# A change to a kernel

A Trainium2 kernel in raw Bass. Each change is traced through the code before it is run; then its result is given, and at the end why.

## The inputs

The reference program's inputs, by name, type and shape:

~~~text
x: float32 [64, 64, 256]
ctx_512: float32 [64, 64, 64]
L0_attn_Wq: float32 [16, 256, 16]
L0_attn_bq: float32 [16, 16]
L0_attn_Wk: float32 [4, 256, 16]
L0_attn_bk: float32 [4, 16]
L0_attn_Wv: float32 [4, 256, 16]
L0_attn_bv: float32 [4, 16]
L0_xattn_Wc: float32 [256, 256]
L0_xattn_bc: float32 [256]
L0_ffn_gate_weight: float32 [64, 256]
L0_ffn_Wg: float32 [64, 176, 256]
L0_ffn_Wu: float32 [64, 176, 256]
L0_ffn_Wd: float32 [64, 256, 176]
L0_ffn_Sg: float32 [352, 256]
L0_ffn_Su: float32 [352, 256]
L0_ffn_Sd: float32 [256, 352]
~~~

## The kernel

This version passes the check below. Parts that the changes do not touch are left out, as marked.

~~~python
import concourse.bass as bass
from concourse import mybir
from contextlib import ExitStack
F32 = mybir.dt.float32
BF16 = mybir.dt.bfloat16
I32 = mybir.dt.int32
U32 = mybir.dt.uint32
ALU = mybir.AluOpType
ACT = mybir.ActivationFunctionType
AX = mybir.AxisListType
B, S, E = 64, 64, 256
H, G, D = 16, 4, 16
NT = B * S // 128
GT = 4
NG = NT // GT
GB = 2 * GT
TOK = 128 * GT
# ... lines 18 to 27 left out
NE, M = 64, 176
MH = M // 2
MS = 352
NGRP, TOPG, TOPK = 8, 3, 6
CAP = 96
EB = 8
NOKEY = float(2 ** 20)
def due(value):
    return not isinstance(value, int) or value > 0
def ready(eng, value):
    return value if isinstance(value, int) else eng.to_reg(value)
def first(i):
    return isinstance(i, int) and i == 0
def before(i):
    return None if first(i) else i - 1
def unrolled(body, n):
    for i in range(n):
        body(i, i < n - 1)
def steps(eng, body, apart=1, n=NG):
    for i in range(apart):
        body(i, True)
    with eng.Fori(apart, n - 1) as i:
        body(i, True)
    body(n - 1, False)
# ... lines 52 to 72 left out
def weight_rows(g):
    h = 1 - (g - NG) // (NG // 2)
    return slice(NE * h, NE * (h + 1))
# ... lines 76 to 84 left out
def routed(g):
    return NG <= g < 2 * NG
# ... lines 87 to 124 left out
def attention_phase(nc, ctx, mem, w):
    def sem(name):
        return ctx.enter_context(nc.semaphore(f"a_{name}"))
    X, ident, ident_bf, mask, half_pow, zeros = (mem[k] for k in ("X", "ident", "ident_bf", "mask", "half_pow", "zeros"))
    xh, xhT, qT, kT, kbd, vT, vbd, ET, E_, mx, mv, st, rstd, nmr, rc, att, oT = (
        mem[k] for k in ("xh", "xhT", "qT", "kT", "kbd", "vT", "vbd", "ET", "E", "mx", "amv", "ast", "arstd", "nmr",
                         "rc", "att", "oT"))
    Sc, O, banks = mem["Sc"], mem["O"], mem["ring"]
    xnT, gate, desc, logT, lg, m4, r4, sc, gs, gs2, g8, gm, tmp, tmp2, t8, wa, rmv, rst, rrstd, rnmr = (
        mem[k] for k in ("xnT", "gate", "desc", "logT", "lg", "m4", "r4", "sc", "gs", "gs2", "g8", "gm", "tmp",
                         "tmp2", "t8", "wa", "rmv", "rst", "rrstd", "rnmr"))
    s_in, s_x0, s_x, s_ctx, n_in, n_x = (w[k] for k in ("s_in", "s_x0", "s_x", "s_ctx", "n_in", "n_x"))
# ... lines 137 to 159 left out
    s_zd = sem("dram_zeroed")
# ... lines 161 to 163 left out
    s_rve = sem("route_vareps")
    s_rpw = sem("route_power")
# ... lines 166 to 171 stand in the diff
    s_ex = sem("logit_exp")
    s_sm = sem("softmax_step")
# ... lines 174 to 177 left out
    s_wa = sem("weights")
# ... lines 179 to 190 left out
    with nc.Block() as block:
        @block.sync
        def _(sp):
# ... lines 194 to 219 left out
                for h in range(2):
                    sp.dma_start(w["ctx2"][64 * h:64 * (h + 1), i % 2], ctx_keys[i]).then_inc(s_c2[i % 2], 16)
# ... lines 222 to 228 stand in the diff
            for g in range(2 * NG):
                if g == 1:
# ... lines 231 to 249 stand in the diff
            def empty_bank(name):
                if ring.emptied(name):
# ... lines 252 to 267 left out
            def keys(g):
# ... lines 269 to 361 left out
            def logits(g):
                out = empty_bank(("LP", g))
                pe.wait_ge(*saved(("XN1", g)))
                for c in range(2):
                    last = nc.tensor.matmul(out[0:NE, :], gate[:, c, :], xnT[:, c, TOK * (g - NG):TOK * (g - NG + 1)],
                                            start=c == 0, stop=c == 1)
                last.then_inc(s_fill, 1)
# ... lines 369 to 507 left out
            def logits(g):
                name = ("LP", g)
                act.wait_ge(s_fill, ring.filled(name))
                if g >= NG + 1:
                    act.wait_ge(s_fill, ring.filled(("LT", g - 1)))
                nc.scalar.copy(logT[:], bank(name)[0:NE, :]).then_inc(s_act, 1)
# ... lines 514 to 585 left out
        def _(dve):
# ... lines 587 to 639 left out
            def logits(g):
                i, name = g - NG, ("LT", g)
                dve.wait_ge(s_fill, ring.filled(name))
                lt = bank(name)[:, 0:GT * NE].rearrange("p (t e) -> p t e", e=NE)
                nc.vector.reduce_max(m4[:], lt, AX.X).then_inc(s_m4, 1)
                dve.wait_ge(s_m4, i + 1)
                nc.vector.tensor_tensor(lg[:], lt, m4[:].unsqueeze(2).to_broadcast([128, GT, NE]),
                                        ALU.subtract).then_inc(s_dve, 1)
# ... lines 648 to 670 left out
            def experts(g):
# ... lines 672 to 679 left out
                    nc.vector.match_replace(tmp2[:, t, :], t8[:, t, :], tmp[:, t, :], -1.0).then_inc(s_te, 1)
# ... lines 681 to 686 stand in the diff
                dve.wait_ge(s_fill, ring.filled(name))
                dve.wait_ge(s_wk, i + 1)
                nc.vector.scalar_tensor_tensor(out=mem["keys"][key_rows(g), half_cols(g)], in0=desc[key_rows(g), :],
                                               scalar=float(TOK * i), in1=bank(name)[key_rows(g), :],
                                               op0=ALU.subtract, op1=ALU.mult).then_inc(s_dve, 1)
# ... lines 692 to 724 left out
        def _(pool):
# ... lines 726 to 750 left out
            def keep(g):
                i = g - NG
                pool.wait_ge(s_gm, 5 * (i + 1))
                nc.gpsimd.tensor_tensor(tmp[:].rearrange("p t (g e) -> p (t g) e", e=NE // NGRP),
                                        lg[:].rearrange("p t (g e) -> p (t g) e", e=NE // NGRP),
                                        gm[:].unsqueeze(2).to_broadcast([128, GT * NGRP, NE // NGRP]),
                                        ALU.mult).then_inc(s_kept, 1)
                pool.wait_ge(s_kept, i + 1)
                nc.gpsimd.tensor_tensor(sc[:], tmp[:], r4[:].unsqueeze(2).to_broadcast([128, GT, NE]),
                                        ALU.mult).then_inc(s_scaled, 1)
            def weigh(g):
# ... lines 762 to 767 stand in the diff
                pool.wait_ge(s_att, m + 1)
                nc.gpsimd.tensor_tensor(X[:, m, :], X[:, m, :], att[:, m % 2, :], ALU.add).then_inc(s_res, 1)
# ... lines 770 to 792 left out
            for m in range(FIRST, LAST):
# ... lines 794 to 803 left out
                if m % 4 == 3 and routed((m - 11) // 4):
                    keep((m - 11) // 4)
                if m % 4 == 0 and routed((m - 12) // 4):
# ... lines 807 to 821 stand in the diff
    s_dn = sem("down")
    s_sh = sem("down_saved")
    s_add = sem("added")
    s_top = sem("top")
    s_cut = sem("cut")
    s_merge = sem("halves_merged")
# ... lines 828 to 918 stand in the diff
                nc.vector.match_replace(kw[:], top2[:, 8 * r:8 * r + 8], src[:], 0.0).then_inc(s_cut, 1)
            dve.wait_ge(s_nz, 2)
            nc.vector.tensor_reduce(lastk[:, 3:4], nz[:], AX.X, ALU.min).then_inc(s_cut, 1)
            nc.vector.tensor_copy(both[NE:128, 0:CAP], top2[0:NE, :]).then_inc(s_merge, 1)
            nc.vector.tensor_copy(both[NE:128, CAP:2 * CAP], top2[NE:128, :]).then_inc(s_merge, 1)
            dve.wait_ge(s_cut, CAP // 8 + 1)
# ... lines 925 to 931 stand in the diff
                nc.vector.match_replace(both[NE:128, :], top[NE:128, 8 * r:8 * r + 8], both[NE:128, :],
                                        0.0).then_inc(s_mcut, 1)
            dve.wait_ge(s_mcut, CAP // 8)
            nc.vector.tensor_copy(thr[NE:128, :], top[NE:128, CAP - 2:CAP - 1]).then_inc(s_thr, 1)
            nc.vector.tensor_copy(thr[0:NE, :], top[NE:128, CAP - 2:CAP - 1]).then_inc(s_thr, 1)
# ... lines 937 to 946 left out
            nc.vector.scalar_tensor_tensor(out=mark[NE:128, :], in0=top[NE:128, :], scalar=-1.0,
                                           in1=mark[NE:128, :], op0=ALU.mult, op1=ALU.add).then_inc(s_mcut, 1)
            nc.vector.tensor_tensor(lastk[NE:128, 2:3], lastk[NE:128, 0:1], lastk[NE:128, 1:2],
                                    ALU.add).then_inc(s_mcut, 1)
            dve.wait_ge(s_mcut, CAP // 8 + 2)
            nc.vector.tensor_scalar(tokf[NE:128, 0:CAP - 1], mark[NE:128, 0:CAP - 1], float(NT * 128), None, ALU.add)
# ... lines 953 to 1181 stand in the diff
    X, wt, lastsb, y0, y1 = (mem[k] for k in ("X", "wt", "lastsb", "y0", "y1"))
    P = mem["banks"]
    s_last = sem("lasts")
# ... lines 1185 to 1188 left out
    s_x = sem("result")
    s_out = sem("stored")
    sums = [y[0:NT * 128, :].rearrange("(g t p) e -> g p t e", p=128, t=GT) for y in w["sums"]]
    out = w["out"].rearrange("(g t p) e -> g p t e", p=128, t=GT)
    with nc.Block() as block:
        @block.sync
        def _(sp):
            for h in range(2):
                sp.dma_start(lastsb[NE * h:NE * (h + 1), :], w["lasts"]).then_inc(s_last, 16)
            for g in range(NG):
                sp.dma_start(y0[:, GT * g:GT * (g + 1), :], sums[0][g]).then_inc(s_y[g], 16)
                sp.dma_start(y1[:, GT * g:GT * (g + 1), :], sums[1][g]).then_inc(s_y[g], 16)
        @block.scalar
        def _(act):
            for g in range(NG):
                act.wait_ge(s_x, g + 1)
                act.dma_start(out[g], X[:, GT * g:GT * (g + 1), :]).then_inc(s_out, 16)
            act.wait_ge(s_out, 16 * NG)
        @block.tensor
        def _(pe):
            pe.wait_ge(s_last, 32)
            for b in range(2 * NG):
                if b >= 8:
                    pe.wait_ge(s_xo, b - 7)
                for t in range(2):
                    at = 256 * (b % NG) + 128 * t
                    rows = weight_rows(NG + b // 2)
                    last = nc.tensor.matmul(P[b % 8][:, E * t:E * (t + 1)], wt[rows, at:at + 128], lastsb[rows, :],
                                            start=True, stop=True)
                last.then_inc(s_ov, 1)
        @block.gpsimd
        def _(pool):
            for g in range(NG):
                rows = slice(GT * g, GT * (g + 1))
                pool.wait_ge(s_y[g], 32)
                nc.gpsimd.tensor_tensor(y0[:, rows, :], y0[:, rows, :], y1[:, rows, :], ALU.add).then_inc(s_sum, 1)
        @block.vector
        def _(dve):
# ... lines 1227 to 1232 left out
            for g in range(NG):
# ... lines 1234 to 1238 left out
                rows = slice(GT * g, GT * (g + 1))
                nc.vector.tensor_tensor(X[:, rows, :], X[:, rows, :], y0[:, rows, :], ALU.add).then_inc(s_x, 1)
def decoder_layer(nc, x, ctx_rows, wq, bq, wk, bk, wv, bv, wc, bc, gate, sgu, sd, wgu, wd, out):
    ctx = ExitStack()
    with ctx:
        def sb(name, shape, dt=F32):
            return stack[-1].enter_context(nc.sbuf_tensor(name, shape, dt))
# ... lines 1246 to 1252 stand in the diff
        mem["X"] = sb("X", [128, NT, E])
        mem["ident"] = sb("ident", [128, 128])
# ... lines 1255 to 1258 left out
        w = dict(gate=gate, x=x, ctx=ctx_rows, wq=wq, bq=bq, wk=wk, bk=bk, wv=wv, bv=bv, wc=wc, bc=bc, rows=rows_d,
# ... lines 1260 to 1272 stand in the diff
                            ("wa", [128, 2, GT, 2 * NE]), ("rmv", [128, 2, GT, 2]), ("rst", [128, GT, 6]),
                            ("rrstd", [128, 2, GT]), ("rnmr", [128, 2, GT])):
            mem[name] = sb(name, shape)
        mem["zeros"] = zeros = sb("zeros", [128, E + NE])
# ... lines 1277 to 1284 left out
        mem["xhT"] = sb("xhT", [128, 2, 2, TOK])
# ... lines 1286 to 1291 left out
        mem["E"] = sb("E", [128, 2, H * S])
# ... lines 1293 to 1311 left out
        w["s_in"] = ctx.enter_context(nc.semaphore("inputs"))
        w["s_x0"] = ctx.enter_context(nc.semaphore("x_first"))
        w["s_x"] = ctx.enter_context(nc.semaphore("x_rest"))
        w["s_ctx"] = ctx.enter_context(nc.semaphore("ctx"))
        w["n_in"], w["n_x"] = 16 * 6, 16 * (NG - 1)
        s_half = ctx.enter_context(nc.semaphore("const_half"))
        with nc.Block() as block:
# ... lines 1319 to 1336 left out
            def _(dve):
                for h in range(2):
                    nc.vector.memset(mem["halfmask"][64 * h:64 * (h + 1), h:h + 1], 1.0)
                    nc.vector.memset(mem["halfmask"][64 * h:64 * (h + 1), 1 - h:2 - h], 0.0)
                nc.vector.memset(mem["kbd"][0][:], 0.0)
                nc.vector.memset(zeros[:], 0.0)
                dve.wait_ge(s_const, 1)
                nc.vector.tensor_copy(mem["ident_bf"][:], mem["ident"][:]).then_inc(s_vconst, 1)
            @block.sync
            def _(sp):
# ... lines 1347 to 1358 left out
        mem["tokens"] = sb("tokens", [CAP, NE], I32)
        w["sgu_sb"] = sb("sgu_sb", [128, 2, 2 * MS])
        w["sd_sb"] = sb("sd_sb", [128, 3, E])
        w["wgu_sb"] = sb("wgu_sb", [128, EB, 8 * MH])
        w["wd_sb"] = sb("wd_sb", [MH, EB, 2 * E])
        w["s_w"] = [ctx.enter_context(nc.semaphore(f"expert_weights{j}")) for j in range(EB)]
# ... lines 1365 to 1367 left out
        with nc.Block() as block:
            @block.sync
            def _(sp):
                sp.dma_start(w["sgu_sb"][:], sgu.rearrange("(c p) n -> p c n", p=128)).then_inc(w["s_moe_in"], 16)
                sp.dma_start(w["sd_sb"][:, 0:2, :], sd[0:256].rearrange("(c p) n -> p c n", p=128)).then_inc(w["s_moe_in"], 16)
                sp.dma_start(w["sd_sb"][0:MS - 256, 2, :], sd[256:MS]).then_inc(w["s_moe_in"], 16)
# ... lines 1374 to 1426 stand in the diff
        final_phase(nc, ctx, mem, w)
def kernel(**inputs):
# ... lines 1429 to 1434 left out
    up = np.concatenate([a["ffn_Wg"], a["ffn_Wu"]], axis=1)
# ... lines 1436 to 1461 left out
~~~

## The check

Each version is built for the chip and then run in the instruction-level simulator with its race detector on. The run must end, and the outputs must be finite and agree with the reference within bounds. A version can fail by a data race, a semaphore race, a deadlock, NaN or inf, wrong values, a read of memory that it has not written, or a refusal by the build. The simulator fills memory that was never written with NaN and refuses most reads of bytes that still belong to an earlier tile. The race detector takes semaphore waits and drains, with what follows from them, as order. Queue order serves between TensorE's matmuls and transposes, except in the row-tile case below; on another engine it does not order a compute instruction's write after an earlier compute instruction's read, whatever the distance. It also counts as data races, when nothing orders them, two engines on one PSUM bank and 32-partition quadrant, reads included; two matmuls from different row tiles of one tiling mode into one bank and quadrant; and two Pool instructions in which different Q7 cores both read or both write the same 16 partitions, the cores being counted from each operand's start partition. A wait on an engine's compute instruction covers its earlier compute instructions. Most reads of SBUF or PSUM bytes last written under another tensor's name are refused, padding included.

## Change 1, to the kernel above

~~~diff
--- before.py
+++ after.py
@@ -166,6 +166,7 @@
     s_rrs = sem("route_rstd")
     s_xn = sem("route_ln_out")
     s_row = [sem(f"rows_stored{k}") for k in range(2)]
+    s_wst = [sem(f"weights_stored{k}") for k in range(2)]
     s_kept = sem("kept_scores")
     s_scaled = sem("scaled_scores")
     s_m4 = sem("logit_max")
@@ -222,7 +223,10 @@
             rows = w["rows"][0:NT * 128, :].rearrange("(g t p) e -> g p t e", p=128, t=GT)
             def store_rows(g):
                 sp.wait_ge(s_xn, GT * (g - NG + 1))
-                sp.dma_start(rows[g - NG], xhT[:, g % 2].rearrange("p c (a e) -> p (c a) e", e=E)).then_inc(s_row[g % 2], 16)
+                sp.dma_start(rows[g - NG, :, :, 0:E], xhT[:, g % 2].rearrange("p c (a e) -> p (c a) e", e=E)).then_inc(s_row[g % 2], 16)
+            def store_weights(g):
+                sp.wait_ge(s_wa, g - NG + 1)
+                sp.dma_start(rows[g - NG, :, :, E:E + NE], wa[:, g % 2, :, weight_rows(g)]).then_inc(s_wst[g % 2], 16)
             x_rows = w["x"].rearrange("(n p) e -> p n e", p=128)
             for g in range(1, NG):
                 sp.dma_start(X[:, g * GT:(g + 1) * GT, :], x_rows[:, g * GT:(g + 1) * GT, :]).then_inc(s_x, 16)
@@ -231,19 +235,24 @@
                     sp.wait_ge(s_clr, 1)
                 if routed(g - 3):
                     store_rows(g - 3)
+                if routed(g - 5):
+                    store_weights(g - 5)
                 if NG - 1 <= g < 2 * NG - 1:
                     load_ctx(g - NG + 1)
                 block_keys(g)
                 if g == 1:
                     late_inputs()
-                    sp.dma_start(w["rows"][NT * 128:, :], zeros[0:CAP, 0:E]).then_inc(s_zd, 16)
+                    sp.dma_start(w["rows"][NT * 128:, :], zeros[0:CAP, 0:E + NE]).then_inc(s_zd, 16)
                 if 2 <= g <= NG + 1:
                     zero_rows(g - 2)
-            for g in range(2 * NG, 2 * NG + 3):
+            for g in range(2 * NG, 2 * NG + 5):
                 if routed(g - 3):
                     store_rows(g - 3)
+                if routed(g - 5):
+                    store_weights(g - 5)
             for k in range(2):
                 sp.wait_ge(s_row[k], 16 * NG // 2)
+                sp.wait_ge(s_wst[k], 16 * NG // 2)
             sp.wait_ge(s_zd, (2 * NG + 1) * 16)
         @block.tensor
         def _(pe):
@@ -681,6 +690,7 @@
                 dve.wait_ge(s_te, 5 * i + 4)
                 if i >= 2:
                     dve.wait_ge(s_fill, ring.filled(("WP", g - 2)))
+                    dve.wait_ge(s_wst[g % 2], 16 * (i // 2))
                 nc.vector.tensor_scalar(wa[:, g % 2, :, key_rows(g)], tmp2[:], 0.0, None, ALU.is_lt).then_inc(s_te, 1)
             def keys(g):
                 i, name = g - NG, ("WP", g)
@@ -762,6 +772,8 @@
                 i = g - NG
                 pool.wait_ge(s_scaled, i + 1)
                 pool.wait_ge(s_te, 5 * (i + 1))
+                if i >= 2:
+                    pool.wait_ge(s_wst[g % 2], 16 * (i // 2))
                 nc.gpsimd.tensor_tensor(wa[:, g % 2, :, weight_rows(g)], sc[:], wa[:, g % 2, :, key_rows(g)],
                                         ALU.mult).then_inc(s_wa, 1)
             def residual(m):
@@ -807,15 +819,32 @@
                     weigh((m - 12) // 4)
                 if 0 <= m - 1 < NT:
                     residual(m - 1)
-def shared_phase(nc, ctx, mem, w):
+GE = 5
+def late_pieces():
+    out = []
+    for g in range(GE, NG):
+        out += [("U", g, u) for u in range(6)] + [("D", g, t) for t in range(GT)]
+    return out
+def moe_phase(nc, ctx, mem, w):
     def sem(name):
-        return ctx.enter_context(nc.semaphore(f"h_{name}"))
+        return ctx.enter_context(nc.semaphore(f"m_{name}"))
     X, ident, xnT, key, wt, kw, nz, top2, both, thr, top, tokf, slot, mark, lastk, sg, su, hT, sh, tokens = (
-        mem[k] for k in ("X", "ident", "xnT", "keys", "wt", "kw", "nz", "top2", "both", "thr", "top", "tokf", "slot", "mark", "lastk", "sg", "su", "hT",
-                         "sh", "tokens"))
+        mem[k] for k in ("X", "ident", "xnT", "keys", "wt", "kw", "nz", "top2", "both", "thr", "top", "tokf", "slot",
+                         "mark", "lastk", "sg", "su", "hT", "sh", "tokens"))
+    xg, xT, sil, hid, wcol, own, lastone = (mem[k] for k in ("xg", "xT", "sil", "hid", "wcol", "own", "lastone"))
+    outs = nz[0:CAP, :].rearrange("p (j e) -> p j e", e=E)
     P = mem["banks"]
-    sgu, sd = w["sgu_sb"], w["sd_sb"]
+    sgu, sd, wgu, wd = w["sgu_sb"], w["sd_sb"], w["wgu_sb"], w["wd_sb"]
+    s_w = w["s_w"]
     MC = [(0, 128), (128, 128), (256, MS - 256)]
+    XP, GP, DP = P[0:2], P[2:4], P[4:6]
+    LATE = late_pieces()
+    LU = {(g, u): k for k, (kind, g, u) in enumerate(LATE) if kind == "U"}
+    LD = {(g, t): k for k, (kind, g, t) in enumerate(LATE) if kind == "D"}
+    AHEAD = 8
+    def at_slot(e):
+        k = AHEAD + e // 2
+        return k if e % 2 == 0 and k < len(LATE) else None
     s_up = sem("up")
     s_sil = sem("silu")
     s_hid = sem("hidden")
@@ -828,91 +857,269 @@
     s_mcut = sem("merge_cut")
     s_nz = sem("keys_or_none")
     s_thr = sem("threshold")
-    s_lk = sem("last_key")
     s_tok = sem("token_step")
     s_tt = sem("tokens_t")
+    s_list = sem("tokens_ready")
     s_over = sem("over")
+    s_late = sem("late_filled")
+    s_lsil = sem("late_silu")
+    s_lhid = sem("late_hidden")
+    s_ladd = sem("late_added")
+    s_g = [sem(f"gathered{j}") for j in range(EB)]
+    s_x = sem("rows_t")
+    s_xe = sem("rows_t_saved")
+    s_wc = sem("slot_weights")
+    s_gu = sem("gate_up")
+    s_esil = sem("expert_silu")
+    s_h = sem("expert_hidden")
+    s_d = sem("expert_down")
+    s_o = sem("weighted")
+    s_s = [sem(f"added{k}") for k in range(2)]
+    s_l = [sem(f"last_stored{j}") for j in range(EB)]
+    def late_drained(k):
+        kind, g, n = LATE[k]
+        i = g - GE
+        if kind == "D":
+            return s_ladd, GT * i + n + 1
+        return (s_lsil if n % 2 == 0 else s_lhid), 3 * i + n // 2 + 1
     with nc.Block() as block:
+        @block.sync
+        def _(sp):
+            def store_last(e):
+                sp.wait_ge(s_o, e + 1)
+                sp.dma_start(w["lasts"][e:e + 1, :], outs[CAP - 1:CAP, e % EB, :]).then_inc(s_l[e % EB], 16)
+            for e in range(NE):
+                if e + EB < NE:
+                    sp.wait_ge(s_gu, e + 1)
+                    sp.dma_start(wgu[:, e % EB, :], w["wgu"][e + EB]).then_inc(s_w[e % EB], 16)
+                    sp.wait_ge(s_d, e + 1)
+                    sp.dma_start(wd[:, e % EB, :], w["wd"][e + EB]).then_inc(s_w[e % EB], 16)
+                if e >= 1:
+                    store_last(e - 1)
+            store_last(NE - 1)
+            for j in range(EB):
+                sp.wait_ge(s_l[j], 16 * (NE // EB))
         @block.tensor
         def _(pe):
-            def up(i):
+            def up(g, u, out):
+                c, k = u // 2, u % 2
+                m0, m = MC[c]
+                for e in range(2):
+                    last = nc.tensor.matmul(out[0:m, :], sgu[:, e, k * MS + m0:k * MS + m0 + m],
+                                            xnT[:, e, TOK * g:TOK * (g + 1)], start=e == 0, stop=e == 1)
+                return last
+            def down(t, out):
                 for c, (m0, m) in enumerate(MC):
-                    for k in range(2):
-                        u = 2 * c + k
-                        if not first(i):
-                            pe.wait_ge(s_sil, 6 * (i - 1) + u + 1)
-                        out = P[u]
-                        for e in range(2):
-                            last = nc.tensor.matmul(out[0:m, :], sgu[:, e, k * MS + m0:k * MS + m0 + m],
-                                                    xnT[:, e, bass.ds(TOK * i, TOK)], start=e == 0, stop=e == 1)
-                        last.then_inc(s_up, 1)
-            def down(i):
+                    last = nc.tensor.matmul(out, hT[0:m, c, 128 * t:128 * (t + 1)], sd[0:m, c, :],
+                                            start=c == 0, stop=c == 2)
+                return last
+            def early_up(g):
+                for u in range(6):
+                    if g >= 1:
+                        pe.wait_ge(s_sil, 6 * (g - 1) + u + 1)
+                    up(g, u, P[u]).then_inc(s_up, 1)
+            def early_down(g):
                 for b in range(2):
-                    if due(2 * i + b - 1):
-                        pe.wait_ge(s_sh, 2 * i + b - 1)
-                    pe.wait_ge(s_hid, 3 * (i + 1))
-                    for t in (2 * b, 2 * b + 1):
-                        for c, (m0, m) in enumerate(MC):
-                            last = nc.tensor.matmul(P[6 + b][:, E * (t % 2):E * (t % 2 + 1)],
-                                                    hT[0:m, c, 128 * t:128 * (t + 1)], sd[0:m, c, :],
-                                                    start=c == 0, stop=c == 2)
-                    last.then_inc(s_dn, 1)
+                    if g >= 1:
+                        pe.wait_ge(s_sh, 2 * (g - 1) + b + 1)
+                    pe.wait_ge(s_hid, 3 * (g + 1))
+                    down(2 * b, P[6 + b][:, 0:E])
+                    down(2 * b + 1, P[6 + b][:, E:2 * E]).then_inc(s_dn, 1)
+            def late(k):
+                kind, g, n = LATE[k]
+                out = P[6 + k % 2]
+                if k < 2:
+                    pe.wait_ge(s_sh, 2 * (GE - 1) + k + 1)
+                else:
+                    pe.wait_ge(*late_drained(k - 2))
+                if kind == "U":
+                    up(g, n, out).then_inc(s_late, 1)
+                else:
+                    pe.wait_ge(s_lhid, 3 * (g - GE + 1))
+                    down(n, out[:, 0:E]).then_inc(s_late, 1)
+            def rows_t(e):
+                j = e % EB
+                pe.wait_ge(s_g[j], 16 * (e // EB + 1))
+                if e >= 2:
+                    pe.wait_ge(s_xe, e - 1)
+                for c in range(2):
+                    last = nc.tensor.transpose(XP[e % 2][0:128, CAP * c:CAP * (c + 1)],
+                                               xg[:, j, 128 * c:128 * (c + 1)], ident[0:CAP, 0:CAP])
+                last.then_inc(s_x, 1)
+            def gate_up(e):
+                j = e % EB
+                pe.wait_ge(s_w[j], 32 * (e // EB + 1))
+                pe.wait_ge(s_xe, e + 1)
+                if e >= 2:
+                    pe.wait_ge(s_h, e - 1)
+                for u in range(4):
+                    for c in range(2):
+                        last = nc.tensor.matmul(GP[e % 2][0:MH, CAP * u:CAP * (u + 1)],
+                                                wgu[:, j, 4 * MH * c + MH * u:4 * MH * c + MH * (u + 1)],
+                                                xT[:, e % 2, c, :], start=c == 0, stop=c == 1)
+                last.then_inc(s_gu, 1)
+            def expert_down(e):
+                j = e % EB
+                pe.wait_ge(s_h, e + 1)
+                if e >= 2:
+                    pe.wait_ge(s_o, e - 1)
+                for u in range(2):
+                    last = nc.tensor.matmul(DP[e % 2][0:CAP, 0:E], hid[:, e % 2, u, :],
+                                            wd[:, j, E * u:E * (u + 1)], start=u == 0, stop=u == 1)
+                last.then_inc(s_d, 1)
             pe.wait_ge(w["s_moe_in"], w["n_moe_in"])
-            up(0)
-            def body(i, more):
-                if more:
-                    up(i + 1)
-                down(i)
-            steps(pe, body)
+            early_up(0)
+            for g in range(1, GE):
+                early_up(g)
+                early_down(g - 1)
+            pe.wait_ge(s_sil, 6 * (GE - 1) + 1)
             pe.wait_ge(s_tok, 6)
             nc.tensor.transpose(P[0][0:CAP, 0:NE], tokf[NE:128, :], ident[NE:128, NE:128]).then_inc(s_tt, 1)
+            early_down(GE - 1)
+            for k in range(AHEAD):
+                late(k)
+            for e in range(NE + 2):
+                if at_slot(e) is not None:
+                    late(at_slot(e))
+                if e < NE:
+                    rows_t(e)
+                if 0 <= e - 1 < NE:
+                    gate_up(e - 1)
+                if e >= 2:
+                    expert_down(e - 2)
         @block.scalar
         def _(act):
-            def body(i, more):
+            def gate(g):
                 for c, (m0, m) in enumerate(MC):
-                    act.wait_ge(s_up, 6 * i + 2 * c + 1)
-                    if not first(i):
-                        act.wait_ge(s_hid, 3 * (i - 1) + c + 1)
-                    nc.scalar.activation(sg[0:m, c, :], P[2 * c][0:m, :],
-                                         ACT.Silu).then_inc(s_sil, 1)
-                    act.wait_ge(s_up, 6 * i + 2 * c + 2)
-                    nc.scalar.copy(su[0:m, c, :],
-                                   P[2 * c + 1][0:m, :]).then_inc(s_sil, 1)
-                if not first(i):
-                    save(i - 1)
-            def save(i):
+                    act.wait_ge(s_up, 6 * g + 2 * c + 1)
+                    if g >= 1:
+                        act.wait_ge(s_hid, 3 * (g - 1) + c + 1)
+                    nc.scalar.activation(sg[0:m, c, :], P[2 * c][0:m, :], ACT.Silu).then_inc(s_sil, 1)
+                    act.wait_ge(s_up, 6 * g + 2 * c + 2)
+                    nc.scalar.copy(su[0:m, c, :], P[2 * c + 1][0:m, :]).then_inc(s_sil, 1)
+            def save_down(g):
                 for b in range(2):
-                    act.wait_ge(s_dn, 2 * i + b + 1)
-                    if due(i):
-                        act.wait_ge(s_add, i)
-                    nc.scalar.copy(sh[:, 2 * b:2 * b + 2, :].rearrange("p t e -> p (t e)"),
-                                   P[6 + b][:]).then_inc(s_sh, 1)
-            steps(act, body, apart=2)
-            save(NG - 1)
+                    act.wait_ge(s_dn, 2 * g + b + 1)
+                    if g >= 1:
+                        act.wait_ge(s_add, g)
+                    nc.scalar.copy(sh[:, 2 * b:2 * b + 2, :].rearrange("p t e -> p (t e)"), P[6 + b][:]).then_inc(s_sh, 1)
+            def late_silu(k):
+                kind, g, n = LATE[k]
+                if kind == "U" and n % 2 == 0:
+                    c, m = n // 2, MC[n // 2][1]
+                    act.wait_ge(s_late, k + 1)
+                    if g == GE:
+                        act.wait_ge(s_hid, 3 * GE)
+                    else:
+                        act.wait_ge(s_lhid, 3 * (g - GE - 1) + c + 1)
+                    nc.scalar.activation(sg[0:m, c, :], P[6 + k % 2][0:m, :], ACT.Silu).then_inc(s_lsil, 1)
+            def save(e):
+                act.wait_ge(s_x, e + 1)
+                if e >= 2:
+                    act.wait_ge(s_gu, e - 1)
+                nc.scalar.copy(xT[:, e % 2].rearrange("p c s -> p (c s)"), XP[e % 2][:, 0:2 * CAP]).then_inc(s_xe, 1)
+            def silu(e):
+                act.wait_ge(s_gu, e + 1)
+                if e >= 2:
+                    act.wait_ge(s_h, e - 1)
+                nc.scalar.activation(sil[:, e % 2], GP[e % 2][0:MH, 0:2 * CAP], ACT.Silu).then_inc(s_esil, 1)
+            gate(0)
+            for g in range(1, GE):
+                gate(g)
+                save_down(g - 1)
+            save_down(GE - 1)
+            for k in range(AHEAD):
+                late_silu(k)
+            for e in range(NE + 1):
+                if at_slot(e) is not None:
+                    late_silu(at_slot(e))
+                if e < NE:
+                    save(e)
+                if e >= 1:
+                    silu(e - 1)
         @block.gpsimd
         def _(pool):
-            def body(i, more):
+            def hidden(g):
                 for c, (m0, m) in enumerate(MC):
-                    pool.wait_ge(s_sil, 6 * i + 2 * c + 2)
-                    if due(2 * i):
-                        pool.wait_ge(s_dn, 2 * i)
+                    pool.wait_ge(s_sil, 6 * g + 2 * c + 2)
+                    if g >= 1:
+                        pool.wait_ge(s_dn, 2 * g)
                     nc.gpsimd.tensor_tensor(hT[0:m, c, :], sg[0:m, c, :], su[0:m, c, :], ALU.mult).then_inc(s_hid, 1)
-                if not first(i):
-                    add(i - 1)
-            def add(i):
-                pool.wait_ge(s_sh, 2 * (i + 1))
-                nc.gpsimd.tensor_tensor(X[:, bass.ds(GT * i, GT), :], X[:, bass.ds(GT * i, GT), :], sh[:],
+            def add(g):
+                pool.wait_ge(s_sh, 2 * (g + 1))
+                nc.gpsimd.tensor_tensor(X[:, GT * g:GT * (g + 1), :], X[:, GT * g:GT * (g + 1), :], sh[:],
                                         ALU.add).then_inc(s_add, 1)
+            def gather(e):
+                j = e % EB
+                if e >= EB:
+                    pool.wait_ge(s_x, e - EB + 1)
+                    pool.wait_ge(s_wc, e - EB + 1)
+                pool.indirect_dma_start(xg[:, j, :], None, w["rows"],
+                                        bass.IndirectOffsetOnAxis(ap=tokens[:, e:e + 1], axis=0)).then_inc(s_g[j], 16)
+            def scatter(e):
+                pool.wait_ge(s_o, e + 1)
+                if e >= 2:
+                    pool.wait_ge(s_s[e % 2], 16 * (e // 2))
+                pool.indirect_dma_start(w["sums"][e % 2],
+                                        bass.IndirectOffsetOnAxis(ap=tokens[0:CAP - 1, e:e + 1], axis=0),
+                                        outs[0:CAP - 1, e % EB, :], None, compute_op=ALU.add).then_inc(s_s[e % 2], 16)
+            hidden(0)
             nc.gpsimd.tensor_scalar(nz[:], key[:], 0.0, NOKEY, ALU.is_equal, ALU.mult).then_inc(s_nz, 1)
             pool.wait_ge(s_nz, 1)
             nc.gpsimd.tensor_tensor(nz[:], nz[:], key[:], ALU.add).then_inc(s_nz, 1)
-            steps(pool, body)
-            add(NG - 1)
+            for g in range(1, GE):
+                hidden(g)
+                add(g - 1)
+            pool.wait_ge(s_list, 1)
+            for e in range(EB):
+                gather(e)
+            add(GE - 1)
+            for e in range(NE):
+                if e >= 3:
+                    scatter(e - 3)
+                if e + EB < NE:
+                    gather(e + EB)
+            for e in range(NE - 3, NE):
+                scatter(e)
+            for k in range(2):
+                pool.wait_ge(s_s[k], 16 * NE // 2)
         @block.vector
         def _(dve):
+            def late_drain(k):
+                kind, g, n = LATE[k]
+                out = P[6 + k % 2]
+                if kind == "U" and n % 2 == 1:
+                    c, m = n // 2, MC[n // 2][1]
+                    dve.wait_ge(s_late, k + 1)
+                    dve.wait_ge(s_lsil, 3 * (g - GE) + c + 1)
+                    nc.vector.tensor_tensor(hT[0:m, c, :], sg[0:m, c, :], out[0:m, :], ALU.mult).then_inc(s_lhid, 1)
+                elif kind == "D":
+                    x = X[:, GT * g + n, :]
+                    dve.wait_ge(s_late, k + 1)
+                    nc.vector.tensor_tensor(x, out[:, 0:E], x, ALU.add).then_inc(s_ladd, 1)
+            def weights(e):
+                j = e % EB
+                dve.wait_ge(s_g[j], 16 * (e // EB + 1))
+                nc.vector.tensor_scalar(wcol[:, j:j + 1], xg[:, j, E + e:E + e + 1], own[:], lastone[:],
+                                        ALU.mult, ALU.add).then_inc(s_wc, 1)
+            def hidden(e):
+                dve.wait_ge(s_esil, e + 1)
+                if e >= 2:
+                    dve.wait_ge(s_d, e - 1)
+                nc.vector.tensor_tensor(hid[:, e % 2].rearrange("p u s -> p (u s)"), sil[:, e % 2],
+                                        GP[e % 2][0:MH, 2 * CAP:4 * CAP], ALU.mult).then_inc(s_h, 1)
+            def weigh(e):
+                j = e % EB
+                dve.wait_ge(s_d, e + 1)
+                dve.wait_ge(s_wc, e + 1)
+                if e >= EB:
+                    dve.wait_ge(s_s[e % 2], 16 * ((e - EB) // 2 + 1))
+                    dve.wait_ge(s_l[j], 16 * (e // EB))
+                nc.vector.tensor_scalar(outs[:, j, :], DP[e % 2][0:CAP, 0:E], wcol[:, j:j + 1], None,
+                                        ALU.mult).then_inc(s_o, 1)
             for r in range(CAP // 8):
                 src = key if r == 0 else kw
-                if due(r):
+                if r >= 1:
                     dve.wait_ge(s_cut, r)
                 nc.vector.max(top2[:, 8 * r:8 * r + 8], src[:]).then_inc(s_top, 1)
                 dve.wait_ge(s_top, r + 1)
@@ -925,7 +1132,7 @@
             nc.vector.tensor_copy(lastk[NE:128, 4:5], lastk[0:NE, 3:4]).then_inc(s_tok, 1)
             dve.wait_ge(s_merge, 2)
             for r in range(CAP // 8):
-                if due(r):
+                if r >= 1:
                     dve.wait_ge(s_mcut, r)
                 nc.vector.max(top[NE:128, 8 * r:8 * r + 8], both[NE:128, :]).then_inc(s_merge, 1)
                 dve.wait_ge(s_merge, r + 3)
@@ -953,229 +1160,24 @@
             nc.vector.tensor_scalar(tokf[NE:128, CAP - 1:CAP], lastk[NE:128, 2:3], -1.0, float(NT * 128),
                                     ALU.mult, ALU.add).then_inc(s_tok, 1)
             dve.wait_ge(s_tt, 1)
-            nc.vector.tensor_copy(tokens[:], P[0][0:CAP, 0:NE])
+            nc.vector.tensor_copy(tokens[:], P[0][0:CAP, 0:NE]).then_inc(s_list, 1)
             dve.wait_ge(s_thr, 2)
             for h in range(2):
                 src, dst = slice(NE * h, NE * (h + 1)), slice(NE * (1 - h), NE * (2 - h))
                 nc.vector.tensor_scalar(kw[dst, :], key[src, :], thr[src, :], None, ALU.is_lt).then_inc(s_over, 1)
             dve.wait_ge(s_over, 2)
             nc.vector.tensor_tensor(wt[:], wt[:], kw[:], ALU.mult)
-def experts_phase(nc, ctx, mem, w):
-    def sem(name):
-        return ctx.enter_context(nc.semaphore(f"e_{name}"))
-    ident, gate, tokens, xg, xT, sil, hid, outs, wcol, own, lastone, lm, le, ls = (
-        mem[k] for k in ("ident", "gate", "tokens", "xg", "xT", "sil", "hid", "outs", "wcol", "own", "lastone", "lm",
-                         "le", "ls"))
-    wgu, wd = w["wgu_sb"], w["wd_sb"]
-    P = mem["banks"]
-    XP, GP, DP, LP = P[0:2], P[2:4], P[4:6], P[6:8]
-    s_w = w["s_w"]
-    s_g = [sem(f"gathered{j}") for j in range(EB)]
-    s_x = sem("rows_t")
-    s_xe = sem("rows_t_saved")
-    s_lg = sem("slot_logits")
-    s_lm = sem("slot_logit_max")
-    s_lb = sem("slot_logit_shift")
-    s_le = sem("slot_logit_exp")
-    s_ls = sem("slot_logit_sum")
-    s_wc = sem("slot_weights")
-    s_gu = sem("gate_up")
-    s_sil = sem("silu")
-    s_h = sem("hidden")
-    s_d = sem("down")
-    s_o = sem("weighted")
-    s_s = [sem(f"added{k}") for k in range(2)]
-    s_l = [sem(f"last_stored{j}") for j in range(EB)]
-    NB = NE // EB
-    with nc.Block() as block:
-        @block.sync
-        def _(sp):
-            def store_last(i, j):
-                e = EB * i + j
-                sp.wait_ge(s_o, e + 1)
-                sp.dma_start(w["lasts"][bass.ds(e, 1), :], outs[CAP - 1:CAP, j, :]).then_inc(s_l[j], 16)
-            def body(i, more):
-                for j in range(EB):
-                    e = EB * i + j
-                    if more:
-                        sp.wait_ge(s_gu, e + 1)
-                        sp.dma_start(wgu[:, j, :], w["wgu"][e + EB]).then_inc(s_w[j], 16)
-                        sp.wait_ge(s_d, e + 1)
-                        sp.dma_start(wd[:, j, :], w["wd"][e + EB]).then_inc(s_w[j], 16)
-                    if j >= 1:
-                        store_last(i, j - 1)
-                    elif not first(i):
-                        store_last(i - 1, EB - 1)
-            unrolled(body, NB)
-            store_last(NB - 1, EB - 1)
-            for j in range(EB):
-                sp.wait_ge(s_l[j], 16 * NB)
-        @block.tensor
-        def _(pe):
-            def rows_t(i, j):
-                e = EB * i + j
-                pe.wait_ge(s_g[j], 16 * (i + 1))
-                if due(e - 1):
-                    pe.wait_ge(s_xe, e - 1)
-                for c in range(2):
-                    last = nc.tensor.transpose(XP[j % 2][:, CAP * c:CAP * (c + 1)],
-                                               xg[:, j, 128 * c:128 * (c + 1)], ident[0:CAP, 0:CAP])
-                last.then_inc(s_x, 1)
-            def logits(i, j):
-                e = EB * i + j
-                pe.wait_ge(s_xe, e + 1)
-                if due(e - 1):
-                    pe.wait_ge(s_lb, e - 1)
-                for c in range(2):
-                    last = nc.tensor.matmul(LP[j % 2][0:CAP, 0:NE], xT[:, j % 2, c, :], gate[:, c, :],
-                                            start=c == 0, stop=c == 1)
-                last.then_inc(s_lg, 1)
-            def gate_up(i, j):
-                e = EB * i + j
-                pe.wait_ge(s_w[j], 32 * (i + 1))
-                pe.wait_ge(s_xe, e + 1)
-                if due(e - 1):
-                    pe.wait_ge(s_h, e - 1)
-                for u in range(4):
-                    for c in range(2):
-                        last = nc.tensor.matmul(GP[j % 2][0:MH, CAP * u:CAP * (u + 1)],
-                                                wgu[:, j, 4 * MH * c + MH * u:4 * MH * c + MH * (u + 1)],
-                                                xT[:, j % 2, c, :], start=c == 0, stop=c == 1)
-                last.then_inc(s_gu, 1)
-            def down(i, j):
-                e = EB * i + j
-                pe.wait_ge(s_h, e + 1)
-                if due(e - 1):
-                    pe.wait_ge(s_o, e - 1)
-                for u in range(2):
-                    last = nc.tensor.matmul(DP[j % 2][0:CAP, 0:E], hid[:, j % 2, u, :],
-                                            wd[:, j, E * u:E * (u + 1)], start=u == 0, stop=u == 1)
-                last.then_inc(s_d, 1)
-            def back(i, j, k):
-                return (i, j - k) if j >= k else (i - 1, j - k + EB)
-            def body(i, more):
-                for j in range(EB):
-                    rows_t(i, j)
-                    for part, k in ((logits, 1), (gate_up, 1), (down, 2)):
-                        if not (isinstance(i, int) and EB * i + j < k):
-                            part(*back(i, j, k))
-            unrolled(body, NB)
-            logits(NB - 1, EB - 1)
-            gate_up(NB - 1, EB - 1)
-            down(NB - 1, EB - 2)
-            down(NB - 1, EB - 1)
-        @block.scalar
-        def _(act):
-            def save(i, j):
-                e = EB * i + j
-                act.wait_ge(s_x, e + 1)
-                if due(e - 1):
-                    act.wait_ge(s_gu, e - 1)
-                nc.scalar.copy(xT[:, j % 2].rearrange("p c s -> p (c s)"), XP[j % 2][:, 0:2 * CAP]).then_inc(s_xe, 1)
-            def silu(i, j):
-                e = EB * i + j
-                act.wait_ge(s_gu, e + 1)
-                if due(e - 1):
-                    act.wait_ge(s_h, e - 1)
-                nc.scalar.activation(sil[:, j % 2], GP[j % 2][0:MH, 0:2 * CAP], ACT.Silu).then_inc(s_sil, 1)
-            def weight_exp(i, j):
-                act.wait_ge(s_lb, EB * i + j + 1)
-                nc.scalar.activation(le[:, j % 2, :], le[:, j % 2, :], ACT.Exp).then_inc(s_le, 1)
-            def body(i, more):
-                for j in range(EB):
-                    save(i, j)
-                    if j >= 1:
-                        weight_exp(i, j - 1)
-                        silu(i, j - 1)
-                    elif not first(i):
-                        weight_exp(i - 1, EB - 1)
-                        silu(i - 1, EB - 1)
-            unrolled(body, NB)
-            weight_exp(NB - 1, EB - 1)
-            silu(NB - 1, EB - 1)
-        @block.vector
-        def _(dve):
-            def logit_shift(i, j):
-                e = EB * i + j
-                dve.wait_ge(s_lg, e + 1)
-                nc.vector.reduce_max(lm[:, j:j + 1], LP[j % 2][0:CAP, 0:NE], AX.X).then_inc(s_lm, 1)
-                dve.wait_ge(s_lm, e + 1)
-                if due(e - 1):
-                    dve.wait_ge(s_wc, e - 1)
-                nc.vector.tensor_scalar(le[:, j % 2, :], LP[j % 2][0:CAP, 0:NE], lm[:, j:j + 1], None,
-                                        ALU.subtract).then_inc(s_lb, 1)
-            def weights(i, j):
-                e = EB * i + j
-                dve.wait_ge(s_le, e + 1)
-                nc.vector.reduce_sum(ls[:, j:j + 1], le[:, j % 2, :], AX.X).then_inc(s_ls, 1)
-                dve.wait_ge(s_ls, 3 * e + 1)
-                nc.vector.reciprocal(ls[:, j:j + 1], ls[:, j:j + 1]).then_inc(s_ls, 1)
-                dve.wait_ge(s_ls, 3 * e + 2)
-                nc.vector.tensor_tensor(ls[:, j:j + 1], ls[:, j:j + 1], own[:], ALU.mult).then_inc(s_ls, 1)
-                dve.wait_ge(s_ls, 3 * e + 3)
-                nc.vector.tensor_scalar(wcol[:, j:j + 1], le[:, j % 2, e:e + 1], ls[:, j:j + 1], lastone[:],
-                                        ALU.mult, ALU.add).then_inc(s_wc, 1)
-            def hidden(i, j):
-                e = EB * i + j
-                dve.wait_ge(s_sil, e + 1)
-                if due(e - 1):
-                    dve.wait_ge(s_d, e - 1)
-                nc.vector.tensor_tensor(hid[:, j % 2].rearrange("p u s -> p (u s)"), sil[:, j % 2],
-                                        GP[j % 2][0:MH, 2 * CAP:4 * CAP], ALU.mult).then_inc(s_h, 1)
-            def weigh(i, j):
-                e = EB * i + j
-                dve.wait_ge(s_d, e + 1)
-                dve.wait_ge(s_wc, e + 1)
-                if not first(i):
-                    dve.wait_ge(s_s[j % 2], 16 * (EB // 2 * (i - 1) + j // 2 + 1))
-                if due(16 * i):
-                    dve.wait_ge(s_l[j], 16 * i)
-                nc.vector.tensor_scalar(outs[:, j, :], DP[j % 2][0:CAP, 0:E], wcol[:, j:j + 1], None,
-                                        ALU.mult).then_inc(s_o, 1)
-            def back(i, j, k):
-                return (i, j - k) if j >= k else (i - 1, j - k + EB)
-            def body(i, more):
-                for j in range(EB):
-                    for part, k in ((logit_shift, 1), (hidden, 1), (weights, 1), (weigh, 2)):
-                        if EB * i + j >= k:
-                            part(*back(i, j, k))
-            unrolled(body, NB)
-            for part in (logit_shift, hidden, weights):
-                part(NB - 1, EB - 1)
-            weigh(NB - 1, EB - 2)
-            weigh(NB - 1, EB - 1)
-        @block.gpsimd
-        def _(pool):
-            def gather(i, j):
-                e = EB * i + j
-                if not first(i):
-                    pool.wait_ge(s_x, e - EB + 1)
-                pool.indirect_dma_start(xg[:, j, :], None, w["rows"],
-                                        bass.IndirectOffsetOnAxis(ap=tokens[:, e:e + 1], axis=0)).then_inc(s_g[j], 16)
-            def scatter(i, j):
-                e = EB * i + j
-                added = 16 * (EB // 2 * i + j // 2)
-                pool.wait_ge(s_o, e + 1)
-                if due(added):
-                    pool.wait_ge(s_s[j % 2], added)
-                pool.indirect_dma_start(w["sums"][j % 2],
-                                        bass.IndirectOffsetOnAxis(ap=tokens[0:CAP - 1, e:e + 1], axis=0),
-                                        outs[0:CAP - 1, j, :], None, compute_op=ALU.add).then_inc(s_s[j % 2], 16)
-            for j in range(EB):
-                gather(0, j)
-            def body(i, more):
-                for j in range(EB):
-                    if j >= 3:
-                        scatter(i, j - 3)
-                    elif not first(i):
-                        scatter(i - 1, j - 3 + EB)
-                    if more:
-                        gather(i + 1, j)
-            unrolled(body, NB)
-            for j in range(EB - 3, EB):
-                scatter(NB - 1, j)
-            for j in range(EB):
-                pool.wait_ge(s_s[j % 2], 16 * NE // 2)
+            for k in range(AHEAD):
+                late_drain(k)
+            for e in range(NE + 2):
+                if e < NE:
+                    weights(e)
+                if 0 <= e - 1 < NE:
+                    hidden(e - 1)
+                if e >= 2:
+                    weigh(e - 2)
+                if at_slot(e) is not None:
+                    late_drain(at_slot(e))
 def final_phase(nc, ctx, mem, w):
     def sem(name):
         return ctx.enter_context(nc.semaphore(f"f_{name}"))
@@ -1246,7 +1248,7 @@
         def pb(name, shape, dt=F32):
             return stack[-1].enter_context(nc.psum_tensor(name, shape, dt))
         stack = [ctx]
-        rows_d = nc.dram_tensor("rows_d", (NT * 128 + CAP, E), F32, kind="Internal").ap()
+        rows_d = nc.dram_tensor("rows_d", (NT * 128 + CAP, E + NE), F32, kind="Internal").ap()
         sums_d = [nc.dram_tensor(f"sum{k}_d", (NT * 128 + CAP, E), F32, kind="Internal").ap() for k in range(2)]
         lasts_d = nc.dram_tensor("lasts_d", (NE, E), F32, kind="Internal").ap()
         mem = {}
@@ -1260,13 +1262,12 @@
                  sums=sums_d, lasts=lasts_d, wgu=wgu, wd=wd, out=out)
         mem["keys"] = sb("keys", [128, NT * 64])
         mem["wt"] = sb("wt", [128, NT * 64])
-        mem["gate"] = sb("gate", [128, 2, NE])
         early = ExitStack()
         stack.append(early)
         mem["xnT"] = sb("xnT", [128, 2, NT * 128])
         attn = ExitStack()
         stack.append(attn)
-        for name, shape in (("desc", [128, TOK]), ("logT", [NE, TOK]), ("lg", [128, GT, NE]),
+        for name, shape in (("gate", [128, 2, NE]), ("desc", [128, TOK]), ("logT", [NE, TOK]), ("lg", [128, GT, NE]),
                             ("m4", [128, GT]), ("r4", [128, GT]), ("sc", [128, GT, NE]), ("gs", [128, GT * NGRP]),
                             ("gs2", [128, GT * NGRP]), ("g8", [128, GT, 8]), ("gm", [128, GT * NGRP]),
                             ("tmp", [128, GT, NE]), ("tmp2", [128, GT, NE]), ("t8", [128, GT, 8]),
@@ -1374,53 +1375,29 @@
                 for j in range(EB):
                     sp.dma_start(w["wgu_sb"][:, j, :], wgu[j]).then_inc(w["s_w"][j], 16)
                     sp.dma_start(w["wd_sb"][:, j, :], wd[j]).then_inc(w["s_w"][j], 16)
-        sh = ExitStack()
-        stack.append(sh)
-        mem["kw"] = sb("kw", [128, NT * 64])
-        mem["nz"] = sb("nz", [128, NT * 64])
-        mem["top2"] = sb("top2", [128, CAP])
-        mem["both"] = sb("both", [128, 2 * CAP])
-        mem["thr"] = sb("thr", [128, 1])
-        mem["top"] = sb("top", [128, CAP])
-        mem["tokf"] = sb("tokf", [128, CAP])
-        mem["slot"] = sb("slot", [128, CAP])
-        mem["mark"] = sb("mark", [128, CAP])
-        mem["lastk"] = sb("lastk", [128, 5])
-        mem["sg"] = sb("sg", [128, 3, TOK])
-        mem["su"] = sb("su", [128, 3, TOK])
-        mem["hT"] = sb("hT", [128, 3, TOK])
-        mem["sh"] = sb("sh", [128, GT, E])
+        moe = ExitStack()
+        stack.append(moe)
+        for name, shape in (("kw", [128, NT * 64]), ("nz", [128, NT * 64]), ("top2", [128, CAP]), ("both", [128, 2 * CAP]),
+                            ("thr", [128, 1]), ("top", [128, CAP]), ("tokf", [128, CAP]), ("slot", [128, CAP]),
+                            ("mark", [128, CAP]), ("lastk", [128, 5]), ("sg", [128, 3, TOK]), ("su", [128, 3, TOK]),
+                            ("hT", [128, 3, TOK]), ("sh", [128, GT, E]), ("xg", [CAP, EB, E + NE]),
+                            ("xT", [128, 2, 2, CAP]), ("sil", [MH, 2, 2 * CAP]), ("hid", [MH, 2, 2, CAP]),
+                            ("wcol", [CAP, EB]), ("own", [CAP, 1]), ("lastone", [CAP, 1])):
+            mem[name] = sb(name, shape)
         with nc.Block() as block:
             @block.gpsimd
             def _(pool):
                 nc.gpsimd.iota(mem["slot"][:], pattern=[[1, CAP]], base=0, channel_multiplier=0,
                                allow_small_or_imprecise_dtypes=True).then_inc(s_iota, 1)
-        shared_phase(nc, ctx, mem, w)
-        stack.pop()
-        sh.close()
-        stack.pop()
-        early.close()
-        mem["xg"] = sb("xg", [CAP, EB, E])
-        mem["xT"] = sb("xT", [128, 2, 2, CAP])
-        mem["sil"] = sb("sil", [MH, 2, 2 * CAP])
-        mem["hid"] = sb("hid", [MH, 2, 2, CAP])
-        mem["outs"] = sb("outs", [CAP, EB, E])
-        mem["wcol"] = sb("wcol", [CAP, EB])
-        mem["lm"] = sb("lm", [CAP, EB])
-        mem["ls"] = sb("ls", [CAP, EB])
-        mem["le"] = sb("le", [CAP, 2, NE])
-        mem["own"] = sb("own", [CAP, 1])
-        mem["lastone"] = sb("lastone", [CAP, 1])
-        with nc.Block() as block:
-            @block.gpsimd
-            def _(pool):
                 nc.gpsimd.memset(mem["own"][:], 1.0).then_inc(s_half, 1)
                 nc.gpsimd.memset(mem["lastone"][:], 0.0).then_inc(s_half, 1)
                 pool.wait_ge(s_half, 2)
                 for m, op, fill in ((mem["own"], ALU.not_equal, 0.0), (mem["lastone"], ALU.not_equal, 1.0)):
                     nc.gpsimd.affine_select(out=m[:], in_=m[:], compare_op=op, fill=fill, base=-(CAP - 1),
                                             pattern=[[0, 1]], channel_multiplier=1).then_inc(s_half, 1)
-        experts_phase(nc, ctx, mem, w)
+        moe_phase(nc, ctx, mem, w)
+        for _ in range(2):
+            stack.pop().close()
         mem["lastsb"] = sb("lastsb", [128, E])
         mem["y0"] = sb("y0", [128, NT, E])
         mem["y1"] = sb("y1", [128, NT, E])
~~~

### Trace

1. Hunks in order.
- `s_wst[2]` is new.
- `store_rows` writes columns 0:E of `rows`, and new `store_weights` writes E:E+NE from `wa`.
- The SP loop issues `store_weights(g - 5)`, the tail grows to 2*NG+5, and the zero fill is 320 wide.
- DVE `experts` and Pool `weigh` gain `s_wst` waits.
- `shared_phase` and `experts_phase` merge into `moe_phase`. Shared groups 5 to 7 become 30 "late" pieces on P[6]/P[7], `outs` becomes a view of `nz`, and slot weights come from gathered columns.
- `rows_d` is widened, `gate` moves to the attention stack, and one `moe` stack replaces two.

2. Are all bytes of `rows` written? Groups 8..15 each write [128,4,256] and [128,4,64]. The tail takes `zeros[0:CAP, 0:E + NE]`, and `zeros` is [128, 320] with a whole memset. So 4192 × 320 is covered. SP waits for `s_row`, `s_wst` at 64 (four stores per parity) and `s_zd`, so later gathers are ordered.

3. Is `wa` overwritten under a store? Pool writes `weight_rows(g)` and DVE writes `key_rows(g)` in slot g%2. Group 8 (i=0) stores half 1 (64:128). At i=2 both engines wait for `s_wst[0]` >= 16. At i=4 the halves swap, so DVE's write would hit the half stored at i=2. The wait is 32, which covers i=0 and i=2. At i=7 it is `s_wst[1]` >= 48, covering i=1, 3, 5. Each next store of a parity follows a `weigh` that waited for the earlier ones, so no other increments can fill the count.

4. Can SP and these waits form a cycle? `weigh(g)` sits at Pool m=4g+12 and needs `store_weights(g-2)`, issued in SP iteration g+3 behind `store_rows(g)`. That needs the layer norm of g, which comes before logits and experts of g. It also needs `block_keys(g+2)`, whose tiles start at m=4g+8. The new wait in SP iteration g is for `weigh(g-5)` at m=4g-8, ahead of group g's tiles at 4g. The last, `weigh(15)`, needs `store_weights(13)` in SP iteration 18, which the longer tail reaches. The bodies of `load_ctx` and `block_keys` are left out; the printed positions show no cycle.

5. Does space suffice? The `moe` list adds to 56,512 B per partition. X 32768, xnT 32768, keys and wt 16384, weights 5632+3072+22528+16384, tokens and ident 768 make 130,304. The sum of 186,816 B leaves about 26 KB below 208 KiB for small constants. At the end `stack.pop().close()` twice matches the two earlier pops and closes, and the blocks have ended.

6. Early groups 0..4. PE: `early_up(g)` then `early_down(g-1)`. At g=1, bank u waits for `s_sil` >= u+1, and the down waits for `s_hid` >= 3. Pool `hidden(1)` waits for `s_dn` >= 2, given by `early_down(0)`, which needs only `hidden(0)`. ACT `save_down(g-1)` waits for `s_add` >= g-1, from `add(g-2)` after `hidden(g-1)`. At the end ACT needs `s_add` >= 4 and `add(3)` is in the g=4 trip, ahead of the `s_list` wait. `add(4)` then waits for `s_sh` 10. This runs through.

7. Is bank P[0] free for the token transpose? `s_sil` >= 25 is the Silu of g=4, c=0, its last reader. DVE copies `tokens` and raises `s_list`. Then Pool gathers, and `rows_t(0)` waits for `s_g[0]` before writing P[0]. Pool has by then passed `s_sil` >= 30 in `hidden(4)`, so P[1]..P[5] are drained as well, carried to PE through `s_g`.

8. Late pieces. k=0,1 wait for `s_sh` 9 and 10, the last reads of P[6], P[7]. For k=2, `late_drained(0)` is `s_lsil` >= 1; for k=3, `s_lhid` >= 1. k=6 (D0) waits for `s_lhid` >= 3, raised by k=1,3,5. k=8 (D2) waits for `s_ladd` >= 1. Parity keeps a U pair on different banks, and each bank has one reader per piece.

9. Are `sg` and `hT` safe? `late_silu` in group 5 waits for `s_hid` 15, so Pool has read `sg`; in group 6 it waits for `s_lhid` >= c+1. DVE's first late `hT` write waits for `s_late` >= 2, which covers `early_down(4)` ahead of it on PE. For group 6, c=0 is k=11, and `s_late` >= 12 covers the D pieces 6..9. X rows 20..31 are DVE's and 0..19 Pool's, so they are disjoint.

10. Interleaving: at e=2, PE does `late(9)` first, needing piece 7, drained before DVE's expert loop. At e=4, `late(10)` needs piece 8, drained by DVE at the end of e=0. The last is k=29 at e=42, needing k=27 from e=38. DVE's `weigh(e-2)` before each drain needs `expert_down(e-2)`, in the same PE trip. In that trip PE waits only for drains from earlier trips. No cycle appears.

11. Could `outs` overwrite live `nz`? DVE's min over `nz` raises `s_cut` to 13 and DVE waits for 13; Pool's writes precede it through `s_nz` 2. `weigh(0)` also follows `s_d`, which descends from `s_list`. At e=8, slot 0 waits for `s_s[0]` >= 16 and `s_l[0]` >= 16: scatter 0 and last row 0. At e=63 these are `s_s[1]` >= 448 and `s_l[7]` >= 112. 8 × 256 equals `nz`'s 2048 columns.

12. Expert buffers: `gather(8)` waits for `s_x` >= 1 and `s_wc` >= 1, so both readers of `xg[:, 0]` are done. `weights(e)` rewrites `wcol[:, j]` after `weigh(e-8)` read it on the same queue. Does anything order this? `hidden(e-2)`, ahead of it, waits for `s_d` >= e-3. `expert_down(e-4)` had waited for `s_o` >= e-5, which completes `weigh(e-6)`. Ordered.
XP, xT, GP, sil, hid and DP are each rewritten after a two-back wait (`s_xe`, `s_gu`, `s_h`, `s_h`, `s_d`, `s_o`).

13. Are the values the same? The old weight was softmax of the row's logits at column e. The stored one is `sc` (masked exponent times `r4`) times the 0/1 choice. A listed token was chosen, so the choice is 1. Padding slots gather zeros, and slot 95 gets `own` 0 and `lastone` 1 as before. `late` D adds PSUM to X directly, with one PSUM input, which is legal on VectorE.

14. Removed waits belonged to removed logits, Exp and `ls` work. The `gate` tile's remaining printed reads are in attention.

15. Nothing found fails. The riskiest access is the reuse of the `wa` halves across the swap at i=4, closed by `dve.wait_ge(s_wst[g % 2], 16 * (i // 2))`. The remaining doubt is the SP order against unseen attention code. The forecast is a pass.

Verdict before the run: it passes the check (chance of passing: 77 in 100).

### Result

The version passed the check. It also gave the right result on a Trainium2 chip.

## Why change 1 passed

A near version failed with a data race:

~~~text
RaceCondition: Single-core race (core 0)
WRITE(wa) without proper synchronization with prior op READ(wa) that updates a_weights_stored1 to 32, but this WRITE only waited on a_weights_stored1 >= 16. The prior op is SDMA packets on HWDGE queue of SP (qSPDynamicHW) engines 0,1,2,3,4,5,6,7,8,9,10,11,12,13,14,15 (#315 on engine 0).
Prior Instruction I-460 :  SP DMACopy wait:S[a_weights]>=4 out=[dt.float32@rows_d_set+491776:[[320, 128], [40960, 4], [1, 64]]] in=[dt.float32@wa_set+576:[[1024, 128], [128, 4], [1, 64]]] queue=qSPDynamicHW mode=Copy oob_is_err=True cce_op=AluOpType.bypass single_packet=False ant_dge_precooked=True  update:S[a_weights_stored1]+=16
[cut]
~~~

From that version to this one:

~~~diff
--- before.py
+++ after.py
@@ -691,4 +691,5 @@
                 if i >= 2:
                     dve.wait_ge(s_fill, ring.filled(("WP", g - 2)))
+                    dve.wait_ge(s_wst[g % 2], 16 * (i // 2))
                 nc.vector.tensor_scalar(wa[:, g % 2, :, key_rows(g)], tmp2[:], 0.0, None, ALU.is_lt).then_inc(s_te, 1)
             def keys(g):
~~~

The easiest place to break is the reuse of `wa[:, g % 2]` under the new asynchronous store. By `weight_rows`, groups 8 to 11 store columns 64:128 and groups 12 to 15 store 0:64. `key_rows` is left out; it is taken to be the other half. At i=2 and 3 DVE therefore writes a half that the pending store does not read. At i=4 and 5 the halves have swapped, and DVE writes exactly what the stores of i=2 and i=3 read.

The near version lacks only `dve.wait_ge(s_wst[g % 2], 16 * (i // 2))`. In its message the read waits for `S[a_weights]>=4`, so g=11, i=3. `wa_set+576` is slot 1 (512) plus column 64, and the store raises `a_weights_stored1` to 32. The racing write is not named; it is likely DVE's `ALU.is_lt` at g=13, i=5. Its inherited order reached only 16, likely from Pool's wait at i=3. The restored line asks for 16 * (5 // 2) = 32.

Pool's own wait comes too late, since `weigh` first needs `s_te` from that DVE write. The wait for `("WP", g - 2)` concerns PE, not the DMA. The deciding rule is in the message: where nothing else orders the write after the reading DMA, it must wait for the full count that this DMA raises. The Trainium skill's DMA page agrees that only the full 16 per DMA shows it finished.

The trace in hindsight. The forecast was right. Step 3 decided it: it saw the swap, DVE's write into a half still being stored, and the wait of 32. It worked i=4 on slot 0; the message shows the fault on slot 1, against the store of i=3, which points to the write at i=5. Step 1 is false in "one `moe` stack replaces two": the diff removes one ExitStack, `sh`, while the old expert tiles sat on `ctx` after `early` closed. The other counts hold on recounting, among them 56,512, 186,816, 448 and 112. Step 3 rested on the unprinted `key_rows`, step 4 on the unprinted `block_keys` and `load_ctx`, and step 13's "masked exponent" on unprinted lines. The pass settles step 4's doubt about SP order in the simulator; the chip run separately gave the right result.

To carry over. When a DMA store is added that reads one half of a double-buffered tile, find the trip where the halves change roles, and check that every engine writing that half, the earliest included, waits for the store's full count.
